# A change to a kernel

A Trainium2 kernel in raw Bass. Each change is traced through the code before it is run; then its result is given, and at the end why.

## The inputs

From the reference program:

~~~python
kernel_name = 'mk_seq_postln_d1_jaxref_r4_e1f632'
~~~

The reference program's inputs, by name, type and shape:

~~~text
L0_attn_X: float32 [8, 1024, 256]
L0_attn_W_Q: float32 [256, 256]
L0_attn_W_K: float32 [256, 256]
L0_attn_W_V: float32 [256, 256]
L0_ffn_w_gate: float32 [704, 256]
L0_ffn_w_up: float32 [704, 256]
L0_ffn_w_down: float32 [256, 704]
~~~

## The kernel

This version passes the check below. Parts that the changes do not touch are left out, as marked.

~~~python
from contextlib import ExitStack
import concourse.bass as bass
from concourse import mybir
F32 = mybir.dt.float32
F32R = mybir.dt.float32r
ALU = mybir.AluOpType
ACT = mybir.ActivationFunctionType
AX_X = mybir.AxisListType.X
NB = 8
L = 1024
D = 256
F = 704
P = 128
QB = 16
NT = L // P
TILES = NB * NT
DH = D // P
CW = 512
FC = 6
FP = FC * P
FH = F // 2
LAST = F - (FC - 1) * P
GAMMA = 0.9
EPS = 1e-5
DTW = 2 * L - P
MAGIC = 2.0 ** 22
SUBNORMAL = 1.5
FLOOR = SUBNORMAL * MAGIC
TIES_DOWN = 1.0 + 2.0 ** -22
MIN_SCALE = 1e-12
LAG = 6
OPEN = 3
WARM = 34
WARM_KEYS = (12, 16)
WARM_VALUES = 5
BLOCKS = 5
LAST_TILE = TILES - 1
R2_BEHIND = 3
SMOOTH = LAST_TILE - 2
FIRST_CROSSING, LAST_CROSSING = 2, LAST_TILE - 1
QUADS = 4
QUAD = P // QUADS
SPLIT = (384, 320)
SPLIT_AT = (0, 384)
PARTS = 3
PART = (240, 240, 224)
PART_AT = (0, 240, 480)
def half_of(b):
    return (b + 1) % 2
def live(i):
    return 0 <= i < TILES
def crosses(i):
    return FIRST_CROSSING <= i <= LAST_CROSSING
def crossing(i):
    return i - FIRST_CROSSING + 1
def wait(eng, sem, value):
    if value > 0:
        eng.wait_ge(sem, value)
def rotation(s):
    b, j = divmod(s, NT)
    if j == 0 and b < NB:
        return 0, 2 * b + 1
    if b < NB - 1 and j in (2, 4, 6):
        return {2: (1, 2 * b + 2), 4: (0, 2 * b + 2), 6: (1, 2 * b + 3)}[j]
    return None
def rotation_count(which, c):
    return 4 * (c // 2) + 2 * (c % 2) + (1 - which) - 3
def values_chunk(s):
    b, j = divmod(s, NT)
    return {3: 2 * b + 2, 7: 2 * b + 3}.get(j) if b < NB - 1 else None
def split_chunk(s):
    b, j = divmod(s, NT)
    return {1: 2 * b + 2, 5: 2 * b + 3}.get(j) if b < NB - 1 else None
def rotation_is_urgent(s):
    return s % NT == NT - 1
def build(nc, x, xt, wq, wk, wv, wg, wu, wd, decay, rope, ident_in, out):
# ... lines 77 to 79 left out
    with ExitStack() as ctx:
        def sb(name, shape, dt=F32):
            return ctx.enter_context(nc.sbuf_tensor(name, shape, dt))
        def sb_before(name, shape):
            with nc.sbuf_tensor(name, shape, F32) as t:
                return t
        def ps(name, shape):
            return ctx.enter_context(nc.psum_tensor(name, shape, F32))
        def sem(name):
            return ctx.enter_context(nc.semaphore(name))
# ... lines 90 to 92 left out
        wgu_l = sb("wgu_l", [P, DH, 2, F], F32R)
        wd_h = sb("wd_h", [P, FC, D], F32R)
        wd_l = sb("wd_l", [P, FC, D], F32R)
        w_first = sb_before("first_gate_up", [P, 2, 2, 2 * D])
# ... lines 97 to 142 left out
        parking = nc.dram_tensor("parking", [2, 2, P, CW], F32, kind="Internal").ap()
        ps_s = ps("ps_s", [P, 2, CW])
        ps_t = ps("ps_t", [P, 2, 4, P])
        ps_g = ps("ps_g", [P, 2, CW])
        ps_oy = ps("ps_oy", [P, 2, CW])
        ps_o = ps_oy[:, 0]
        ps_y = ps_oy[:, 1]
        r1 = ps_o[:, 0:D]
        r1_scratch = ps_o[:, D:2 * D]
# ... lines 152 to 235 left out
        r2_done = sem("r2_done")
        y2_done = sem("y2_done")
# ... lines 238 to 277 left out
        def landed_half(g):
            return landing[:, g, :].rearrange("p (a n i) -> p a n i", a=QUADS, n=NT // 2)
        def keys_by_quad(t):
            return t.rearrange("p n (a i) -> p a n i", a=QUADS)
        def half_of_keys(g):
            return slice(g * NT // 2, (g + 1) * NT // 2)
        def last_probs_at(g):
            return ps_s[:, g].rearrange("p (n q) -> p n q", n=NT // 2)
        def x_magnitude_at(i):
            if i == LAST_TILE:
                return ps_o[:, D:2 * D]
            return ps_s[:, 0, 0:D] if i == LAST_TILE - 1 else ps_y[:, D:2 * D]
        def xqt_at(i):
            return x_magnitude_at(i).rearrange("p (h n) -> p h n", h=DH)
        def gate_up_at(i, r):
            bank = ps_s[:, 1] if r == 2 and i == LAST_TILE - 1 else ps_g[:, r % 2]
            return bank[:, 0:2 * PART[r]].rearrange("p (g n) -> p g n", g=2)
        def last_gate_up_at(r):
            return (ps_g, ps_s)[r][:, :, 0:SPLIT[r]]
        def part(r):
            return slice(PART_AT[r], PART_AT[r] + PART[r])
        last_y = ps_g[:, 1, 0:D]
        last_out = rot_b[:, 0, 0:D]
        last_moments = (rot_b[:, 1, 0:6], rot_b[:, 1, 8:14])
# ... lines 302 to 307 left out
        last_h = [h[:, LAST_TILE % 2, SPLIT_AT[r]:SPLIT_AT[r] + SPLIT[r]] for r in range(2)]
        last_he = (ps_o[:, 0:SPLIT[0]], ps_g[:, 0, 0:SPLIT[1]])
        last_ht_h = xt_h[:].rearrange("p a n -> p (a n)")[:, 0:FP].rearrange("p (c n) -> p c n", c=FC)
        last_ht_l = xt_l[:].rearrange("p a n -> p (a n)")[:, 0:FP].rearrange("p (c n) -> p c n", c=FC)
# ... lines 312 to 316 left out
        ps_t_pair = ps_t[:].rearrange("p a b n -> p a (b n)")
        first_bank = (ps_g[:], ps_s[:], ps_t_pair)
        first_cos = (rot_a[:], h[:, :, 0:CW], prob[:].rearrange("p (a n) -> p a n", a=2))
        first_sin = (rot_b[:], ps_s[:], ps_t_pair)
        first_table = (rope_first[:, 2:4], rope_first[:, 0:2], rope_t[:, 2:4])
        first_v_bank = (ps_g[:], ps_t_pair)
        minus_ident = ht_h[:, 0, :]
        warm = ht_h[:, 1:3, :].rearrange("p a n -> p (a n)")
        def first_turned(t, r, a):
            if r == 1:
                return t[:, 0, a]
            at = half_of(0) * (DH * L) + a * L + (CW if r == 2 else 0)
            return t[:, at:at + CW]
        WG = FC + 3
        w_units = "p (u n) -> p u n"
        w_scale_buffers = (r2, yout, xv, hsc, r2)
        def w_values(m):
            if m == 2:
                return w_last[:]
            return w_first[:, m] if m < 2 else w_down[:, :, (m - 3) * FH:(m - 2) * FH]
        def w_magnitude(m):
            return ps_oy[:, :, 0:CW if m < 3 else FH]
        def w_scale(m, which):
            n = (CW if m < 3 else FH) // QB
            t = w_scale_buffers[m][:]
            if m == 3:
                t = t.rearrange("p a n -> p (a n)")
            return t[:, which * 2 * n:(which + 1) * 2 * n]
        def w_max(m):
            n = 2 * (CW if m < 3 else FH) // QB
            return ps_oy[:, 0, 0:n] if m == 2 else ps_t_pair[:, m % 3, 0:n]
        def w_blocks(t):
            return t.rearrange("p u (n k) -> p u n k", k=QB)
        def w_spread(m, which):
            n = (CW if m < 3 else FH) // QB
            return w_scale(m, which).rearrange(w_units, u=2).unsqueeze(3).to_broadcast([P, 2, n, QB])
        def w_bank(g):
            return ps_g[:, g % 2].rearrange("p (a n) -> p a n", a=4)
        @block.sync
        def _(sp):
            def load_gate_up(m):
                for g, w in enumerate((wg, wu)):
                    sp.dma_start(w_values(m)[:, :, g * D:(g + 1) * D],
                                 w[2 * m * P:2 * (m + 1) * P, :].rearrange("(u p) d -> p u d", p=P))\
                        .then_inc(w_arrived[m], 16)
            def load_last_gate_up():
                for g, w in enumerate((wg, wu)):
                    sp.dma_start(w_values(2)[:, 0, g * D:(g + 1) * D], w[4 * P:5 * P, :]).then_inc(w_arrived[2], 16)
                    sp.dma_start(w_values(2)[0:LAST, 1, g * D:(g + 1) * D], w[5 * P:F, :]).then_inc(w_arrived[2], 16)
            def load_projection(n):
                sp.dma_start(first_w[n].rearrange("p (a n) -> p a n", a=DH),
                             (wk, wq, wv)[n].rearrange("(a p) n -> p a n", p=P)).then_inc(wqkv_arrived[n], 16)
# ... lines 369 to 380 left out
            def load_residual(i):
                if live(i):
                    wait(sp, r1_done, i)
                    sp.dma_start(xres[:], x_tiles[i]).then_inc(xres_in, 16)
# ... lines 385 to 393 left out
            def load_rope(s):
                b, j = divmod(s, NT)
                if j in (1, 5) and b < NB - 1:
                    sp.wait_ge(rotmul_done, 8 * b + (2 if j == 1 else 6))
                    sp.dma_start(rope_t[:], rope[j // 4]).then_inc(rope_in, 16)
            def store(i):
                if live(i):
                    wait(sp, y2_done, i + 1)
                    sp.dma_start(out_tiles[i], yout[:]).then_inc(out_stored, 16)
            def park(i, g):
                if crosses(i):
                    sp.wait_ge(turned_done[g], crossing(i))
                    wait(sp, landed[g], 16 * QUADS * (crossing(i) - 2))
                    sp.dma_start(parking[i % 2, g], turned[:, g, :]).then_inc(parked[g], 16)
# ... lines 408 to 506 left out
        def _(pe):
            def product(dst, terms, last_inc, start=True, stop=True):
                n = len(terms)
                for i, (a_h, a_l, b_h, b_l) in enumerate(terms):
                    pe.matmul(dst, a_h, b_h, start=(start and i == 0), stop=False)
                    pe.matmul(dst, a_h, b_l, start=False, stop=False)
                    mm = pe.matmul(dst, a_l, b_h, start=False, stop=(stop and i == n - 1))
                if last_inc is not None:
                    mm.then_inc(last_inc, 1)
            def transposes(dst, sources, done):
                for i, src in enumerate(sources):
                    r = src.shape[0]
                    mm = pe.transpose(dst[:, i, 0:r], src, ident[0:r, 0:r])
                mm.then_inc(done, 1)
            def project(which, bank, xs, done):
                for m in range(2):
                    cols = slice(which * D + m * P, which * D + (m + 1) * P)
                    product(bank[:, m, :],
                            [(wqkv_h[:, a, cols], wqkv_l[:, a, cols], xs[0][:, a, :], xs[1][:, a, :])
                             for a in range(DH)], done if m == 1 else None)
            def values(bank, xs, done):
                for n in range(4):
                    rows = slice(n * P, (n + 1) * P)
                    product(bank[:, n // 2, (n % 2) * D:(n % 2 + 1) * D],
                            [(xs[0][:, a, rows], xs[1][:, a, rows], wqkv_h[:, a, 2 * D:], wqkv_l[:, a, 2 * D:])
                             for a in range(DH)], done if n % 2 else None)
            def first_values(c):
                bank, xs = first_v_bank[c], first_xt[c]
                for n in range(4):
                    rows = slice(n * P, (n + 1) * P)
                    product(bank[:, n // 2, (n % 2) * D:(n % 2 + 1) * D],
                            [(xs[0][:, a, rows], xs[1][:, a, rows], wqkv_h[:, a, 2 * D:], wqkv_l[:, a, 2 * D:])
                             for a in range(DH)], first_p_done[3 + c] if n % 2 else None, start=n % 2 == 0, stop=n % 2 == 1)
            def first_values_rest(c):
# ... lines 541 to 543 left out
                for n in range(2):
                    mm = pe.matmul(first_v_bank[c][:, n, :], minus_ident,
                                   v_h[:, at + 2 * n * D:at + 2 * (n + 1) * D], start=False, stop=True,
                                   skip_group_check=True)
                mm.then_inc(first_vrest_done[c], 1)
            def unread_products(dst, n):
                for _ in range(n):
                    mm = pe.matmul(dst, warm[:, 0:P], warm, start=True, stop=True)
                return mm
            def first_keys():
                bank, xs = first_bank[0], first_xt[0]
# ... lines 555 to 565 left out
                for m in range(2):
                    for a in range(DH):
                        mm = pe.matmul(bank[:, m, :], wqkv_l[:, a, cols[m]], xs[0][:, a, :], start=False,
                                       stop=a == DH - 1)
                mm.then_inc(first_p_done[0], 1)
            def weight_transposes(g):
                if g < FC:
                    pe.wait_ge(wquant_done, g // 2 + 1)
                    r = LAST if g == FC - 1 else P
                    sources = [w_values(g // 2)[0:r, g % 2, n * P:(n + 1) * P] for n in range(4)]
                else:
                    pe.wait_ge(wquant_done, BLOCKS)
                    sources = [w_down[:, u, c * P:(c + 1) * P] for c in (2 * (g - FC), 2 * (g - FC) + 1)
                               for u in range(2)]
                if g < 2:
                    pe.wait_ge(first_vl_done[0], 1)
                else:
                    pe.wait_ge(wtl_done, g - 1)
                if g in (2, 3):
                    pe.wait_ge(rotmul_done, 2)
                transposes(w_bank(g), sources, wt_done)
            def scores(i, kc):
                if live(i):
                    b, j = divmod(i, NT)
                    if i == 0 and kc == 0:
                        pe.wait_ge(first_kql_done[0], 2)
                        pe.wait_ge(first_kql_done[1], 2)
                    if i == 0 and kc == 1:
                        pe.wait_ge(first_kql_done[2], 2)
                    wait(pe, kql_done, 4 * b - (1 - kc) if j < 4 else 4 * b + 1)
                    wait(pe, exp_done, i)
                    def key(t, a):
                        at = half_of(b) * (DH * L) + a * L + kc * CW
                        return t[:, at:at + CW]
                    cols = slice((j % 4) * P, (j % 4 + 1) * P)
                    product(ps_s[:, kc, :],
                            [(q_h[:, j // 4, a, cols], q_l[:, j // 4, a, cols], key(k_h, a), key(k_l, a))
                             for a in range(DH)], s_done if kc == 1 else None)
            def prob_transposes(i, g):
                wait(pe, decayed, 2 * i + g + 1)
                if i == 0:
                    pe.wait_ge(first_vl_done[1], 1)
                else:
                    pe.wait_ge(ptl_done[g], i)
                if i == LAST_TILE:
                    wait(pe, exp_done, TILES)
                transposes(last_probs_at(g) if i == LAST_TILE else ps_t[:, g],
                           [prob[:, n * P:(n + 1) * P] for n in range(4 * g, 4 * g + 4)], pt_done)
            def over_keys(i, tiles):
                def val(t, n):
                    at = half_of(i // NT) * (NT * D) + n * D
                    return t[:, at:at + D]
                return [(pt_h[:, n, :], pt_l[:, n, :], val(v_h, n), val(v_l, n)) for n in tiles]
            def values_product_first(i):
                if live(i):
                    wait(pe, ptl_done[0], i + 1)
                    wait(pe, vl_done, 2 * (i // NT))
                    wait(pe, x1_done, i)
                    if i == 0:
                        pe.wait_ge(first_vl_done[0], 1)
                        pe.wait_ge(wgrid_done, BLOCKS)
                    product(ps_o[:, 0:D], over_keys(i, range(NT // 2)), o_first_done, stop=False)
            def values_product_second(i):
                if live(i):
                    wait(pe, ptl_done[1], i + 1)
                    product(ps_o[:, 0:D], over_keys(i, range(NT // 2, NT)), o_done, start=False)
            def x1_transposes(i):
                if live(i):
                    wait(pe, xq_done, i + 1)
                    transposes(xqt_at(i), [xv[:, a * P:(a + 1) * P] for a in range(DH)], xqt_done)
            def gate_up(i, r):
                if live(i):
                    wait(pe, xqtl_done, i + 1)
                    if r == 2 and i == LAST_TILE - 1:
                        wait(pe, ptl_done[1], TILES)
                    elif r == 2:
                        wait(pe, h_done, PARTS * i + 1)
                    else:
                        wait(pe, h_done, PARTS * i)
                    if i == 0:
                        pe.wait_ge(wtl_done, FC)
                    product(gate_up_at(i, r),
                            [(xqt_h[:, a, :], xqt_l[:, a, :], wgu_h[:, a, :, part(r)], wgu_l[:, a, :, part(r)])
                             for a in range(DH)], gu_done)
            def h_transposes(i, g):
                if live(i):
                    wait(pe, hq_done, 2 * i + g + 1)
                    h_row = h[:, i % 2, :]
                    transposes(ps_t[:, g], [h_row[:, n * P:(n + 1) * P] for n in range(4)] if g == 0 else
                               [h_row[:, 4 * P:5 * P], h_last[:]], ht_done)
            def down(i):
                if live(i):
                    wait(pe, htl_done, 2 * i + 2)
                    wait(pe, r2_done, i)
                    if i + 1 < LAST_TILE - 1:
                        wait(pe, xqtl_done, i + 2)
                    if i == 0:
                        pe.wait_ge(wtl_done, WG)
                    product(ps_y[:, 0:D], [(ht_h[:, n, :], ht_l[:, n, :], wd_h[:, n, :], wd_l[:, n, :])
                                           for n in range(FC - 1)], None, stop=False)
                    pe.matmul(ps_y[:, 0:D], ht_h[:, FC - 1, :], wd_h[:, FC - 1, :], start=False, stop=False)
                    mm = pe.matmul(ps_y[:, 0:D], ht_h[:, FC - 1, :], wd_l[:, FC - 1, :], start=False, stop=True)
                    if i == LAST_TILE - 3:
                        mm = unused_products(ps_y[:, D:2 * D], 18)
                    mm.then_inc(y_done, 1)
            def unused_products(dst, n):
                for _ in range(n):
                    mm = pe.matmul(dst, wd_h[:, 0, 0:P], wd_h[:, 1, :], start=True, stop=True)
                return mm
            def last_gate_up(r):
                wait(pe, xqtl_done, TILES)
                wait(pe, h_done, PARTS * LAST_TILE - 1 + r)
                for g in range(2):
                    cols = slice(SPLIT_AT[r], SPLIT_AT[r] + SPLIT[r])
                    product(last_gate_up_at(r)[:, g],
                            [(xqt_h[:, a, :], xqt_l[:, a, :], wgu_h[:, a, g, cols], wgu_l[:, a, g, cols])
                             for a in range(DH)], last_gu_done if g == 1 else None)
            def last_h_transposes(r):
                pe.wait_ge(last_hq_done, r + 1)
                wait(pe, htl_done, 2 * LAST_TILE)
                if r == 1:
                    pe.wait_ge(last_hcopy_done, 1)
                h_row = h[:, LAST_TILE % 2, :]
                transposes(ps_t[:, r], [h_last[:] if n == FC - 1 else h_row[:, n * P:(n + 1) * P]
                                        for n in range(3 * r, 3 * r + 3)], last_ht_done)
            def last_down(r):
                pe.wait_ge(last_htl_done, r + 1)
                if r == 0:
                    product(last_y, [(last_ht_h[:, n, :], last_ht_l[:, n, :], wd_h[:, n, :], wd_l[:, n, :])
                                     for n in range(3)], None, stop=False)
                else:
                    product(last_y, [(last_ht_h[:, n, :], last_ht_l[:, n, :], wd_h[:, n, :], wd_l[:, n, :])
                                     for n in range(3, FC - 1)], None, start=False, stop=False)
                    pe.matmul(last_y, last_ht_h[:, FC - 1, :], wd_h[:, FC - 1, :], start=False, stop=False)
                    pe.matmul(last_y, last_ht_h[:, FC - 1, :], wd_l[:, FC - 1, :], start=False, stop=True)\
                        .then_inc(last_y_done, 1)
            def project_next(which, c):
                if c == 1:
                    pe.wait_ge(first_xl_done[1], 1)
                else:
                    pe.wait_ge(xtl_done, c - 1)
                project(which, ps_g, (xt_h, xt_l), k_done if which else q_done)
            def values_next(c):
                pe.wait_ge(xtl_done, c - 1)
                values(ps_g, (xt_h, xt_l), v_done)
            pe.wait_ge(warm_set, 1)
            unread_products(ps_s[:, 0, 0:D], WARM)
            first_keys()
            pe.wait_ge(wqkvl_done, 2)
            project(0, first_bank[1], first_xt[0], first_p_done[1])
            unread_products(ps_t_pair[:, 1, 0:D], WARM_KEYS[0]).then_inc(unread_done, 1)
            pe.wait_ge(first_mul_done[0], 2)
            unread_products(ps_g[:, 0, 0:D], WARM_KEYS[1])
            pe.wait_ge(first_xl_done[1], 1)
            pe.wait_ge(wscale_done, 2)
            project(1, first_bank[2], first_xt[1], first_p_done[2])
            pe.wait_ge(wqkvl_done, 3)
            pe.wait_ge(first_mul_done[0], 2)
            first_values(0)
            pe.wait_ge(first_rot_done[1], 2)
            unread_products(ps_s[:, 0, 0:D], WARM_VALUES)
            first_values_rest(0)
            unread_products(ps_s[:, 0, 0:D], WARM_VALUES)
            pe.wait_ge(ident_arrived, 16)
            weight_transposes(0)
            scores(0, 0)
            weight_transposes(1)
            pe.wait_ge(first_rot_done[2], 2)
            pe.wait_ge(wscale_done, BLOCKS)
            first_values(1)
            scores(0, 1)
            first_values_rest(1)
            pe.wait_ge(wtl_done, 2)
            project_next(0, 1)
            scores(1, 0)
            scores(1, 1)
            weight_transposes(2)
            weight_transposes(3)
            prob_transposes(0, 0)
            prob_transposes(0, 1)
            weight_transposes(4)
            weight_transposes(5)
            values_product_first(0)
            values_product_second(0)
            weight_transposes(6)
            scores(2, 0)
            weight_transposes(7)
            weight_transposes(8)
            scores(2, 1)
            prob_transposes(1, 0)
            prob_transposes(1, 1)
            pe.wait_ge(wtl_done, WG)
            project_next(1, 2)
            def step(s):
                now, one, two, three, four, five, six = (s - lag for lag in range(7))
                j = s % NT
                rot, c_v = rotation(s), values_chunk(s)
                def projection():
                    wait(pe, h_done, PARTS * (four + 1))
                    if s == OPEN:
                        pe.wait_ge(rotmul_done, 4)
                    if rot is not None:
                        project_next(*rot)
                    if c_v is not None:
                        values_next(c_v)
                def projected():
                    if rot is not None:
                        pe.wait_ge(rotmul_done, 2 * rotation_count(*rot) + 2)
                    if c_v is not None:
                        pe.wait_ge(vl_done, c_v - 1)
# ... lines 776 to 841 left out
                    gate_up(three, 1)
                    gate_up(three, 2)
                elif j == 4:
                    scores(now, 0)
                    down(five)
                    projection()
                    scores(now, 1)
                    values_product_first(two)
                    x1_transposes(three)
                    values_product_second(two)
                    projected()
                    gate_up(three, 0)
                    gate_up(three, 1)
                    h_transposes(four, 0)
                    h_transposes(four, 1)
                    gate_up(three, 2)
                elif j == 5:
                    scores(now, 0)
                    down(five)
                    values_product_first(two)
                    values_product_second(two)
                    x1_transposes(three)
                    scores(now, 1)
                    projected()
                    gate_up(three, 0)
                    gate_up(three, 1)
                    h_transposes(four, 0)
                    h_transposes(four, 1)
                    gate_up(three, 2)
                elif j == 6:
                    scores(now, 0)
                    down(five)
                    projection()
                    scores(now, 1)
                    values_product_first(two)
                    x1_transposes(three)
                    values_product_second(two)
                    projected()
                    gate_up(three, 0)
                    gate_up(three, 1)
                    h_transposes(four, 0)
                    h_transposes(four, 1)
                    gate_up(three, 2)
                else:
                    scores(now, 0)
                    scores(now, 1)
                    down(five)
                    projection()
                    values_product_first(two)
                    x1_transposes(three)
                    values_product_second(two)
                    projected()
                    gate_up(three, 0)
                    gate_up(three, 1)
                    h_transposes(four, 0)
                    h_transposes(four, 1)
                    gate_up(three, 2)
            for s in range(OPEN, LAST_TILE):
                step(s)
            last = LAST_TILE
            scores(last, 0)
            down(last - 5)
            values_product_first(last - 2)
            scores(last, 1)
            x1_transposes(last - 3)
            values_product_second(last - 2)
            gate_up(last - 3, 0)
            gate_up(last - 3, 1)
            h_transposes(last - 4, 0)
            h_transposes(last - 4, 1)
            gate_up(last - 3, 2)
            down(last - 4)
            values_product_first(last - 1)
            values_product_second(last - 1)
            x1_transposes(last - 2)
            prob_transposes(last, 0)
            prob_transposes(last, 1)
            gate_up(last - 2, 0)
            gate_up(last - 2, 1)
            gate_up(last - 2, 2)
            h_transposes(last - 3, 0)
            h_transposes(last - 3, 1)
            values_product_first(last)
            values_product_second(last)
            x1_transposes(last - 1)
            down(last - 3)
            gate_up(last - 1, 0)
            gate_up(last - 1, 1)
            gate_up(last - 1, 2)
            h_transposes(last - 2, 0)
            h_transposes(last - 2, 1)
            x1_transposes(last)
            last_gate_up(0)
            last_gate_up(1)
            down(last - 2)
            h_transposes(last - 1, 0)
            h_transposes(last - 1, 1)
            pe.wait_ge(last_h_done, 1)
            down(last - 1)
            unused_products(ps_g[:, 1, D:2 * D], 18)
            last_h_transposes(0)
            last_h_transposes(1)
            last_down(0)
            last_down(1)
        @block.scalar
        def _(act):
            def first_weight_high(n):
                act.wait_ge(wqkv_arrived[n], 16)
                act.copy(wqkv_h[:, :, first_w_at[n]], first_w[n].rearrange("p (a n) -> p a n", a=DH))\
                    .then_inc(wqkvh_done, 1)
            def first_x_high(c):
                act.wait_ge(first_x_arrived[c], 32 if c == 0 else 16)
                nc.scalar.copy(first_xt[c][0], first_x[c]).then_inc(first_xh_done[c], 1)
            def first_rotated_high(r, a):
                act.wait_ge(first_rot_done[r], a + 1)
                nc.scalar.copy(first_turned(q_h if r == 1 else k_h, r, a), first_cos[r][:, a, :])\
                    .then_inc(first_kqh_done[r], 1)
            def first_values_high(c):
                act.wait_ge(first_p_done[3 + c], 2)
                at = half_of(0) * (NT * D) + c * 4 * D
                nc.scalar.copy(v_h[:, at:at + 4 * D], first_v_bank[c].rearrange("p a n -> p (a n)"))\
                    .then_inc(first_vh_done[c], 1)
            def first_values_low(c):
                act.wait_ge(first_vrest_done[c], 1)
                at = half_of(0) * (NT * D) + c * 4 * D
                nc.scalar.copy(v_l[:, at:at + 4 * D], first_v_bank[c].rearrange("p a n -> p (a n)"))\
                    .then_inc(first_vl_done[c], 1)
            def set_minus_ident():
                act.wait_ge(ident_arrived, 16)
                nc.scalar.mul(minus_ident, ident[:], -1.0).then_inc(minus_ident_set, 1)
            def weight_magnitude(m):
                act.wait_ge(wn_done, m + 1)
                wait(act, wgrid_done, m)
                if m == 1:
                    act.wait_ge(wscale_done, 3)
                nc.scalar.activation(w_magnitude(m), w_values(m), ACT.Abs, scale=MAGIC).then_inc(wabs_done, 1)
            def weight_high(g):
                act.wait_ge(wt_done, g + 1)
                if g < FC:
                    r = LAST if g == FC - 1 else P
                    dst = wgu_h[:, :, :, g * P:g * P + r].rearrange("p a g n -> p g a n")
                    src = w_bank(g).rearrange("p (g a) n -> p g a n", g=2)[:, :, :, 0:r]
                else:
                    m = g - FC
                    dst = wd_h[:, 2 * m:2 * m + 2, :].rearrange("p c (a n) -> p c a n", a=2)
                    src = w_bank(g).rearrange("p (c a) n -> p c a n", c=2)
                nc.scalar.copy(dst, src).then_inc(wth_done, 1)
            def new_x_high(c):
                act.wait_ge(q_done, c - 1)
                if c == 2:
                    act.wait_ge(first_p_done[4], 2)
                act.wait_ge(xin_in, 16 * (c - 1))
                nc.scalar.copy(xt_h[:], xin[:]).then_inc(xth_done, 1)
            def rotated_high(which, c):
                b = (c - 1) // 2
                wait(act, rot_done, 2 * rotation_count(which, c) + 2)
                wait(act, s_done, NT * b + (4 if which == 0 and c % 2 == 0 else 0))
                if which:
                    for a in range(DH):
                        at = half_of(c // 2) * (DH * L) + a * L + (c % 2) * CW
                        ins = nc.scalar.copy(k_h[:, at:at + CW], rot_a[:, a, :])
                else:
                    ins = nc.scalar.copy(q_h[:, c % 2], rot_a[:])
                ins.then_inc(kqh_done, 1)
            def new_values_high(c, i):
                wait(act, o_done, NT * (c // 2 - 1))
                wait(act, v_done, 2 * (c - 2) + i + 1)
                at = half_of(c // 2) * (NT * D) + ((c % 2) * 4 + 2 * i) * D
                nc.scalar.copy(v_h[:, at:at + 2 * D], ps_g[:, i, :]).then_inc(vh_done, 1)
            def tanh(i, r):
                if live(i):
                    wait(act, gu_done, PARTS * i + r + 1)
                    wait(act, h_done, PARTS * (i - 1) + r + 1)
                    if i == 0:
                        act.wait_ge(wqkvl_done, 3)
                    nc.scalar.activation(th[:, part(r)], gate_up_at(i, r)[:, 0], ACT.Tanh if i < SMOOTH else ACT.Silu,
                                         scale=0.5 if i < SMOOTH else 1.0).then_inc(tanh_done, 1)
            def probs_high(i, g):
                wait(act, (o_first_done, o_done)[g], i)
                n = i if i < FIRST_CROSSING else FIRST_CROSSING
                wait(act, pt_done, 2 * n + g + 1)
                nc.scalar.copy(pt_h[:, half_of_keys(g), :], last_probs_at(g) if i == LAST_TILE else ps_t[:, g])\
                    .then_inc(pth_done[g], 1)
            def landed_high(i, g):
                if crosses(i):
                    act.wait_ge(landed[g], 16 * QUADS * crossing(i))
                    wait(act, (o_first_done, o_done)[g], i)
                    nc.scalar.copy(keys_by_quad(pt_h[:, half_of_keys(g), :]), landed_half(g)).then_inc(pth_done[g], 1)
            def landed_copied(i):
                if crosses(i):
                    act.wait_ge(landed[1], 16 * QUADS * crossing(i))
                    wait(act, ptl_done[1], i)
                    wait(act, htl_done, 2 * (i - 3) + 2)
                    nc.scalar.copy(keys_by_quad(ps_t[:, 1]), landed_half(1)).then_inc(copied, 1)
            def x_magnitude(i):
                if live(i):
                    wait(act, xn_done, i + 1)
                    if i == LAST_TILE:
# ... lines 1040 to 1047 left out
            def h_magnitude(i):
                if live(i):
                    wait(act, hn_done, i + 1)
                    wait(act, htl_done, 2 * i)
                    if crosses(i + 2):
                        wait(act, ptl_done[1], i + 3)
                    nc.scalar.activation(he, h[:, i % 2, 0:F], ACT.Abs, scale=MAGIC).then_inc(habs_done, 1)
            def x1_high(i):
                if live(i):
                    wait(act, xqt_done, i + 1)
                    wait(act, gu_done, PARTS * i)
                    nc.scalar.copy(xqt_h[:], xqt_at(i)).then_inc(xqth_done, 1)
# ... lines 1060 to 1073 left out
            def r1_mean(i):
                if live(i):
                    wait(act, r1_done, i + 1)
                    wait(act, x1_done, i)
                    nc.scalar.activation(r1_scratch, r1, ACT.Identity, scale=-1.0 / D,
                                         accum_out=nm[:, 0:1]).then_inc(nm1_done, 1)
            def r1_squares(i):
                if live(i):
                    wait(act, nm1_done, i + 1)
                    wait(act, ve_done, i)
                    nc.scalar.activation(r1_scratch, r1, ACT.Square, bias=nm[:, 0:1],
                                         accum_out=sq[:, 0:1]).then_inc(sq1_done, 1)
            def first_norm(i):
                if live(i):
                    wait(act, nb_done, i + 1)
                    wait(act, r2_done, i - 3)
                    nc.scalar.activation(x1[:, i % 4, :], r1, ACT.Identity, bias=nb[:, 0:1],
                                         scale=rs[:, 0:1]).then_inc(x1_done, 1)
            def r2_mean(i):
                if live(i):
                    wait(act, r2_done, i + 1)
                    wait(act, nb_done, i + R2_BEHIND if i else 0)
                    nc.scalar.activation(x1[:, i % 4, :], r2[:], ACT.Identity, scale=-1.0 / D,
                                         accum_out=nm[:, 1:2]).then_inc(nm2_done, 1)
            def r2_squares(i):
                if live(i):
                    wait(act, nm2_done, i + 1)
                    nc.scalar.activation(x1[:, i % 4, :], r2[:], ACT.Square, bias=nm[:, 1:2],
                                         accum_out=sq[:, 1:2]).then_inc(sq2_done, 1)
            def output(i):
                if live(i):
                    wait(act, sq2_done, i + 1)
                    wait(act, nb_done, i + 1 + R2_BEHIND)
                    wait(act, out_stored, 16 * i)
                    nc.scalar.activation(yout[:], r2[:], ACT.Identity, bias=nb[:, 1:2],
                                         scale=rs[:, 1:2]).then_inc(y2_done, 1)
            def h_high(i, g):
                if live(i):
                    wait(act, y_done, i)
                    wait(act, ht_done, 2 * i + g + 1)
                    lo, hi = ((0, 4), (4, FC))[g]
                    nc.scalar.copy(ht_h[:, lo:hi, :], ps_t[:, g, 0:hi - lo]).then_inc(hth_done, 1)
            def last_tanh(r):
                act.wait_ge(last_gu_done, r + 1)
                nc.scalar.activation(last_th[r], last_gate_up_at(r)[:, 0], ACT.Silu)\
                    .then_inc(last_tanh_done, 1)
            def last_h_magnitude(r):
                act.wait_ge(last_hn_done, r + 1)
                if r == 0:
                    wait(act, xqtl_done, TILES)
                else:
                    act.wait_ge(last_h_done, 1)
                nc.scalar.activation(last_he[r], last_h[r], ACT.Abs, scale=MAGIC).then_inc(last_habs_done, 1)
            def last_h_high(r):
                act.wait_ge(last_ht_done, r + 1)
                nc.scalar.copy(last_ht_h[:, 3 * r:3 * r + 3, :], ps_t[:, r, 0:3]).then_inc(last_hth_done, 1)
# ... lines 1130 to 1431 left out
        def _(dve):
            tt = nc.vector.tensor_tensor
            stt = nc.vector.scalar_tensor_tensor
            def blocks(t):
                return t.rearrange("p (n k) -> p n k", k=QB)
            def first_weight_low(n):
                dve.wait_ge(wqkvh_done, n + 1)
                tt(wqkv_l[:, :, first_w_at[n]], first_w[n].rearrange("p (a n) -> p a n", a=DH),
                   wqkv_h[:, :, first_w_at[n]].bitcast(F32), ALU.subtract).then_inc(wqkvl_done, 1)
            def first_x_low():
                dve.wait_ge(first_xh_done[0], 1)
                tt(first_xt[0][1], first_x[0], first_xt[0][0].bitcast(F32), ALU.subtract)\
                    .then_inc(first_xl_done[0], 1)
# ... lines 1445 to 1455 left out
            def first_turn(r, a):
                dve.wait_ge(first_mul_done[r], 2)
                tt(first_cos[r][:, a, :], first_cos[r][:, a, :], first_sin[r][:, 1 - a, :],
                   ALU.add if a else ALU.subtract).then_inc(first_rot_done[r], 1)
            def weight_max(m):
# ... lines 1461 to 1470 left out
                nc.vector.tensor_reduce(w_max(m).rearrange(w_units, u=2), w_blocks(w_values(m)), AX_X, ALU.max,
                                        apply_absolute_value=True).then_inc(wmax_done, 1)
            def weight_scales(m):
                dve.wait_ge(wmax_done, m + 1)
                nc.vector.tensor_scalar(w_scale(m, 1), w_max(m), TIES_DOWN / 6.0, MIN_SCALE, ALU.mult, ALU.max)
                nc.vector.tensor_scalar(w_scale(m, 0), w_max(m), 1.0 / (6.0 * TIES_DOWN), MIN_SCALE / TIES_DOWN,
                                        ALU.mult, ALU.max).then_inc(wscale_done, 1)
            def weight_reciprocals(m):
                dve.wait_ge(wscale_done, m + 1)
                nc.vector.reciprocal(w_scale(m, 1), w_scale(m, 1)).then_inc(winv_done, 1)
            def weight_shift(m):
                dve.wait_ge(wabs_done, m + 1)
                stt(out=w_values(m), in0=w_magnitude(m), scalar=FLOOR, in1=w_values(m), op0=ALU.max,
                    op1=ALU.add).then_inc(wshift_done, 1)
            def weight_grid(m):
                dve.wait_ge(wshift_done, m + 1)
                stt(out=w_values(m), in0=w_magnitude(m), scalar=FLOOR, in1=w_values(m), op0=ALU.max,
                    op1=ALU.subtract).then_inc(wgrid_done, 1)
            def weight_low(g):
                dve.wait_ge(wth_done, g + 1)
                if g < FC:
                    r = LAST if g == FC - 1 else P
                    dst = wgu_l[:, :, :, g * P:g * P + r].rearrange("p a g n -> p g a n")
                    hi = wgu_h[:, :, :, g * P:g * P + r].rearrange("p a g n -> p g a n")
                    src = w_bank(g).rearrange("p (g a) n -> p g a n", g=2)[:, :, :, 0:r]
                else:
                    m = g - FC
                    dst = wd_l[:, 2 * m:2 * m + 2, :].rearrange("p c (a n) -> p c a n", a=2)
                    hi = wd_h[:, 2 * m:2 * m + 2, :].rearrange("p c (a n) -> p c a n", a=2)
                    src = w_bank(g).rearrange("p (c a) n -> p c a n", c=2)
                tt(dst, src, hi.bitcast(F32), ALU.subtract).then_inc(wtl_done, 1)
            def rot_mul(which, c, i):
                n = rotation_count(which, c)
# ... lines 1504 to 1509 left out
                tab = rope_t[:, 2 * which + i, :].unsqueeze(1).to_broadcast([P, 2, CW])
                tt((rot_a, rot_b)[i][:], ps_g[:], tab, ALU.mult).then_inc(rotmul_done, 1)
            def v_low(c, i):
                wait(dve, vh_done, 2 * (c - 2) + i + 1)
                at = half_of(c // 2) * (NT * D) + ((c % 2) * 4 + 2 * i) * D
                ins = tt(v_l[:, at:at + 2 * D], ps_g[:, i, :], v_h[:, at:at + 2 * D].bitcast(F32), ALU.subtract)
                if i == 1:
                    ins.then_inc(vl_done, 1)
            def block_max(src, sc, done):
                nc.vector.tensor_reduce(sc[:, 2, :], blocks(src), AX_X, ALU.max,
                                        apply_absolute_value=True).then_inc(done, 1)
            def block_scales(sc, done, which=0):
                nc.vector.tensor_scalar(sc[:, 0, :], sc[:, 2, :], TIES_DOWN / 6.0, MIN_SCALE * TIES_DOWN, ALU.mult,
                                        ALU.max, accum_out=unread[:, which:which + 1]).then_inc(done, 1)
            def reciprocals(sc, done):
                nc.vector.reciprocal(sc[:, 1, :], sc[:, 0, :]).then_inc(done, 1)
            def gated(i, r):
                if live(i) and i < SMOOTH:
                    wait(dve, tanh_done, PARTS * i + r + 1)
                    stt(out=th[:, part(r)], in0=th[:, part(r)], scalar=1.0, in1=gate_up_at(i, r)[:, 0],
                        op0=ALU.add, op1=ALU.mult).then_inc(silu_done, 1)
# ... lines 1531 to 1544 left out
            def h_max(i):
                if live(i):
                    wait(dve, h_done, PARTS * (i + 1))
                    wait(dve, hq_done, 2 * i)
                    if i == 0:
                        dve.wait_ge(wquant_done, BLOCKS)
                    block_max(h[:, i % 2, 0:F], hsc, hmax_done)
            def h_scales(i):
                if live(i):
                    wait(dve, hmax_done, i + 1)
                    block_scales(hsc, hscale_done)
            def h_reciprocals(i):
                if live(i):
                    wait(dve, hscale_done, i + 1)
                    reciprocals(hsc, hinv_done)
            def h_shift(i):
                if live(i):
                    hv = h[:, i % 2, 0:F]
                    wait(dve, habs_done, i + 1)
                    stt(out=hv, in0=he, scalar=FLOOR, in1=hv, op0=ALU.max, op1=ALU.add).then_inc(hshift_done, 1)
            def h_grid(i):
                if live(i):
                    hv = h[:, i % 2, 0:F]
                    wait(dve, hshift_done, i + 1)
                    stt(out=hv, in0=he, scalar=FLOOR, in1=hv, op0=ALU.max, op1=ALU.subtract).then_inc(hgrid_done, 1)
# ... lines 1570 to 1579 left out
            def probs_low(i, g):
                dve.wait_ge(pth_done[g], i + 1)
                keys = half_of_keys(g)
                tt(pt_l[:, keys, :], last_probs_at(g) if i == LAST_TILE else ps_t[:, g],
                   pt_h[:, keys, :].bitcast(F32), ALU.subtract).then_inc(ptl_done[g], 1)
            def turn(i, g):
                if crosses(i):
                    dve.wait_ge(decayed, 2 * i + g + 1)
                    wait(dve, parked[g], 16 * (crossing(i) - 1))
                    nc.vector.transpose(turned[:, g, :].rearrange("p (c n q) -> p n c q", c=QUADS, n=NT // 2),
                                        prob[:, g * CW:(g + 1) * CW]).then_inc(turned_done[g], 1)
# ... lines 1591 to 1598 left out
            def x_shift(i):
                if live(i):
                    wait(dve, xabs_done, i + 1)
                    stt(out=xv[:], in0=x_magnitude_at(i), scalar=FLOOR, in1=xv[:], op0=ALU.max,
                        op1=ALU.add).then_inc(xshift_done, 1)
            def x_grid(i):
                if live(i):
                    wait(dve, xshift_done, i + 1)
                    stt(out=xv[:], in0=x_magnitude_at(i), scalar=FLOOR, in1=xv[:], op0=ALU.max, op1=ALU.subtract)\
                        .then_inc(xgrid_done, 1)
            def xqt_low(i):
                if live(i):
                    wait(dve, xqth_done, i + 1)
                    tt(xqt_l[:], xqt_at(i), xqt_h[:].bitcast(F32), ALU.subtract).then_inc(xqtl_done, 1)
            def row_inverse(i):
                if live(i):
                    if i < OPEN or i == LAST_TILE:
                        wait(dve, r1_done, i)
                    wait(dve, exp_done, i + 1)
                    nc.vector.reciprocal(rinv[:], esum[:, i % 2:i % 2 + 1]).then_inc(rinv_done, 1)
            def row_max(i):
                if live(i):
                    wait(dve, s_done, i + 1)
                    wait(dve, exp_done, i - 1)
                    nc.vector.tensor_reduce(nmax[:, i % 2:i % 2 + 1], ps_s[:].rearrange("p a n -> p (a n)"), AX_X,
                                            ALU.max, negate=True).then_inc(max_done, 1)
            def first_residual(i):
                if live(i):
                    wait(dve, rinv_done, i + 1)
                    wait(dve, xres_in, 16 * (i + 1))
                    wait(dve, o_done, i + 1)
                    stt(out=r1, in0=r1, scalar=rinv[:, 0:1], in1=xres[:],
                        op0=ALU.mult, op1=ALU.add).then_inc(r1_done, 1)
            def second_residual(i):
                if live(i):
                    wait(dve, y_done, i + 1)
                    wait(dve, y2_done, i)
                    tt(r2[:], ps_y[:, 0:D], x1[:, i % 4, :], ALU.add).then_inc(r2_done, 1)
            def x_max(i):
                if live(i):
                    wait(dve, x1_done, i + 1)
                    wait(dve, xq_done, i)
                    block_max(x1[:, i % 4, :], xsc, xmax_done)
            def x_scales(i):
                if live(i):
                    wait(dve, xmax_done, i + 1)
                    block_scales(xsc, xscale_done, 1)
            def x_reciprocals(i):
                if live(i):
                    wait(dve, xscale_done, i + 1)
                    reciprocals(xsc, xinv_done)
            def last_moments_of(n, src, done):
                dve.wait_ge(done[0], done[1])
                nc.vector.bn_stats(last_moments[n], src).then_inc(last_stats_done, 1)
                dve.wait_ge(last_stats_done, n + 1)
                nc.vector.bn_aggr(last_mean[n], last_moments[n]).then_inc(last_mean_done, 1)
            def last_first_norm():
                dve.wait_ge(last_rs_done, 1)
                nc.vector.tensor_scalar(x1[:, LAST_TILE % 4, :], r1, last_mean[0][:, 0:1], last_rs[0],
                                        ALU.subtract, ALU.mult).then_inc(x1_done, 1)
            def last_silu(r):
                gu = last_gate_up_at(r)
                dve.wait_ge(last_tanh_done, r + 1)
                wait(dve, ht_done, 2 * (LAST_TILE - 1))
                tt(last_h[r], last_th[r], gu[:, 1], ALU.mult).then_inc(last_h_done, 1)
            def last_h_scales(r):
                dve.wait_ge(last_h_done, r + 1)
                block_max(last_h[r], last_scales[r], last_hmax_done)
                dve.wait_ge(last_hmax_done, r + 1)
                block_scales(last_scales[r], last_hscale_done)
                dve.wait_ge(last_hscale_done, r + 1)
                reciprocals(last_scales[r], last_hinv_done)
# ... lines 1671 to 1686 left out
            def last_second_residual():
                dve.wait_ge(last_y_done, 1)
                wait(dve, y2_done, LAST_TILE)
                tt(r2[:], last_y, x1[:, LAST_TILE % 4, :], ALU.add).then_inc(last_r2_done, 1)
            def last_output():
                dve.wait_ge(last_rs_done, 2)
                nc.vector.tensor_scalar(last_out, r2[:], last_mean[1][:, 0:1], last_rs[1],
                                        ALU.subtract, ALU.mult).then_inc(last_out_done, 1)
# ... lines 1695 to 2120 left out
        def _(pool):
            tt = nc.gpsimd.tensor_tensor
            def blocks(t):
                return t.rearrange("p (n k) -> p n k", k=QB)
            def first_x_low():
                pool.wait_ge(first_xh_done[1], 1)
                tt(first_xt[1][1], first_x[1], first_xt[1][0].bitcast(F32), ALU.subtract)\
                    .then_inc(first_xl_done[1], 1)
            def first_turn(a):
                pool.wait_ge(first_mul_done[0], 2)
                tt(first_cos[0][:, a, :], first_cos[0][:, a, :], first_sin[0][:, 1 - a, :],
                   ALU.add if a else ALU.subtract).then_inc(first_rot_done[0], 1)
            def first_rotated_low(r, a):
                pool.wait_ge(first_kqh_done[r], a + 1)
                tt(first_turned(q_l if r == 1 else k_l, r, a), first_cos[r][:, a, :],
                   first_turned(q_h if r == 1 else k_h, r, a).bitcast(F32), ALU.subtract)\
                    .then_inc(first_kql_done[r], 1)
            def weight_units(m):
                pool.wait_ge(winv_done, m + 1)
                v = w_values(m)
                tt(w_blocks(v), w_blocks(v), w_spread(m, 1), ALU.mult).then_inc(wn_done, 1)
            def weight_values(m):
# ... lines 2143 to 2150 left out
                tt(w_blocks(v), w_blocks(v), w_spread(m, 0), ALU.mult).then_inc(wquant_done, 1)
            def times_scale(dst, src, sc, which, first=0):
                n, at = src.shape[1] // QB, first // QB
                return tt(blocks(dst), blocks(src), sc[:, which, at:at + n].unsqueeze(2).to_broadcast([P, n, QB]),
                          ALU.mult)
            def doubled(src, sc):
                twice = [P, 2, LAST // QB, QB]
                return tt(h_last[:].rearrange("p (u n k) -> p u n k", u=2, k=QB),
                          blocks(src).unsqueeze(1).to_broadcast(twice),
                          sc.unsqueeze(1).unsqueeze(3).to_broadcast(twice), ALU.mult)
            def rotate(which, c, a):
                wait(pool, rotmul_done, 2 * rotation_count(which, c) + 2)
                tt(rot_a[:, a, :], rot_a[:, a, :], rot_b[:, 1 - a, :], ALU.add if a else ALU.subtract)\
                    .then_inc(rot_done, 1)
# ... lines 2165 to 2173 left out
            def new_x_low(c):
                wait(pool, xth_done, c - 1)
                tt(xt_l[:], xin[:], xt_h[:].bitcast(F32), ALU.subtract).then_inc(xtl_done, 1)
            def h_units(i):
                if live(i):
                    hv = h[:, i % 2, 0:F]
                    wait(pool, hinv_done, i + 1)
                    times_scale(hv, hv, hsc, 1).then_inc(hn_done, 1)
# ... lines 2182 to 2191 left out
            def x_quantised(i):
                if live(i):
                    wait(pool, xgrid_done, i + 1)
                    times_scale(xv[:], xv[:], xsc, 0).then_inc(xq_done, 1)
# ... lines 2196 to 2202 left out
            def norm_columns(i):
                return slice(0 if live(i) and i < LAST_TILE else 1, 2 if live(i - R2_BEHIND) else 1)
# ... lines 2205 to 2220 left out
            def norm_shift(i):
                if i >= 0:
                    at = norm_columns(i)
                    wait(pool, rs_done, i + 1)
                    tt(nb[:, at], nm[:, at], rs[:, at], ALU.mult).then_inc(nb_done, 1)
# ... lines 2226 to 2232 left out
            def decay_half(i, g):
                if live(i):
                    wait(pool, exp_done, i + 1)
                    lo = L - P - P * (i % NT) + g * CW
                    keys = slice(g * CW, (g + 1) * CW)
                    tt(prob[:, keys], prob[:, keys], decay_t[:, lo:lo + CW], ALU.mult).then_inc(decayed, 1)
            def last_inverse(n):
                pool.wait_ge(last_mean_done, n + 1)
                nc.gpsimd.tensor_scalar(last_ve[n], last_mean[n][:, 1:2], 1.0, EPS, ALU.mult, ALU.add)                    .then_inc(last_ve_done, 1)
                pool.wait_ge(last_ve_done, n + 1)
                tt(last_rs[n], last_ve[n], mhalf[:, 0:1], ALU.pow).then_inc(last_rs_done, 1)
            def last_h_units(r):
                pool.wait_ge(last_hinv_done, r + 1)
                times_scale(last_h[r], last_h[r], last_scales[r], 1).then_inc(last_hn_done, 1)
# ... lines 2247 to 2484 left out
    return decay, np.ascontiguousarray(rope), np.eye(P, dtype=f)
def kernel(L0_attn_X, L0_attn_W_Q, L0_attn_W_K, L0_attn_W_V, L0_ffn_w_gate, L0_ffn_w_up, L0_ffn_w_down):
# ... lines 2487 to 2489 left out
    def even_then_odd(w):
        w = np.asarray(w)
        return np.ascontiguousarray(np.concatenate([w[:, 0::2], w[:, 1::2]], axis=1))
# ... lines 2493 to 2507 left out
    args = [nc.dram_tensor(n, a.shape, mybir.dt.from_np(a.dtype), kind="ExternalInput").ap()
            for n, a in arrays.items()]
    out = nc.dram_tensor("out", arrays["x"].shape, F32, kind="ExternalOutput").ap()
# ... lines 2511 to 2514 left out
~~~

## The check

Each version is built for the chip and then run in the instruction-level simulator with its race detector on. The run must end, and the outputs must be finite and agree with the reference within bounds. A version can fail by a data race, a semaphore race, a deadlock, NaN or inf, wrong values, a read of memory that it has not written, or a refusal by the build. The simulator fills memory that was never written with NaN and refuses most reads of bytes that still belong to an earlier tile.

## Change 1, to the kernel above

~~~diff
--- before.py
+++ after.py
@@ -665,8 +665,6 @@
                                            for n in range(FC - 1)], None, stop=False)
                     pe.matmul(ps_y[:, 0:D], ht_h[:, FC - 1, :], wd_h[:, FC - 1, :], start=False, stop=False)
                     mm = pe.matmul(ps_y[:, 0:D], ht_h[:, FC - 1, :], wd_l[:, FC - 1, :], start=False, stop=True)
-                    if i == LAST_TILE - 3:
-                        mm = unused_products(ps_y[:, D:2 * D], 18)
                     mm.then_inc(y_done, 1)
             def unused_products(dst, n):
                 for _ in range(n):
@@ -937,10 +935,13 @@
             h_transposes(last - 1, 0)
             h_transposes(last - 1, 1)
             pe.wait_ge(last_h_done, 1)
+            unused_products(ps_g[:, 1, D:2 * D], 12)
             down(last - 1)
-            unused_products(ps_g[:, 1, D:2 * D], 18)
+            unused_products(ps_g[:, 1, D:2 * D], 9)
             last_h_transposes(0)
+            unused_products(ps_g[:, 1, D:2 * D], 4)
             last_h_transposes(1)
+            unused_products(ps_g[:, 1, D:2 * D], 4)
             last_down(0)
             last_down(1)
         @block.scalar
~~~

### Trace

1. The hunks, in order.
   - Hunk 1: in `down(i)`, the branch `if i == LAST_TILE - 3: mm = unused_products(ps_y[:, D:2 * D], 18)` goes. It touches `ps_y` columns 256 to 511 and which matmul carries `y_done` for tile 60.
   - Hunk 2a: 12 products into `ps_g[:, 1, D:2 * D]` are added between `pe.wait_ge(last_h_done, 1)` and `down(last - 1)`.
   - Hunk 2b: the 18 products after `down(last - 1)` become 9.
   - Hunk 2c: 4 are added after `last_h_transposes(0)` and 4 after `last_h_transposes(1)`, all into the same half of `ps_g` bank 1.

2. Hunk 1, increment count. LAST_TILE = 128/... must be computed: NT = 8, TILES = 64, so LAST_TILE = 63 and the tile concerned is 60. Without the branch, `mm` is the matmul with `wd_l[:, FC - 1, :]`, `stop=True`, and `mm.then_inc(y_done, 1)` still runs once. Waits such as `wait(dve, y_done, i + 1)` see the same totals. That matmul is the last to write `ps_y[:, 0:D]`, and the Trainium skill's TensorE page says matmuls complete in program order, so `y_done` still means a complete sum.

3. Hunk 1, lost writes. Does anything read `ps_y[:, D:2 * D]` expecting the removed products? That half is `x_magnitude_at(i)` for tiles up to 61; tile 62 uses `ps_s[:, 0, 0:D]` and tile 63 uses `ps_o[:, D:2 * D]`. `down(last - 3)` is issued after `x1_transposes(last - 1)`, beyond the last use of that half, which `gate_up(last - 2, ...)` has already passed by waiting on `xqtl_done`. No reader in the printed lines takes the dummy result. The dummy's `start=True` also cleared bank bits, but `down(61)` opens with its own `start=True`. Nothing depended on it.

4. Hunk 2a, operands. `unused_products` multiplies `wd_h[:, 0, 0:P]` [128,128] by `wd_h[:, 1, :]` [128,256] into 256 fp32 columns, within one 2 KiB bank. Chunks 0 and 1 of `wd_h` were filled at the start (`wtl_done` to WG before `down(0)`). The function is defined in the same block, so the name resolves.

5. Hunk 2a, the live data. `last_gate_up_at(0)` is `ps_g[:, :, 0:384]`, so bank 1 holds the up values in columns 0 to 383, overlapping 256 to 383 of the new destination. Could the dummies destroy up values still to be read? The reader is `last_silu(0)`: `tt(last_h[r], last_th[r], gu[:, 1], ALU.mult).then_inc(last_h_done, 1)`. The dummies sit after `pe.wait_ge(last_h_done, 1)`. The printed increments of that semaphore are the two `last_silu` calls; the caller's order is left out, but `last_h_scales(r)` and `last_h_magnitude(1)` use r + 1 and 1 consistently with r = 0 first. That wait closes the read.

6. Other users of bank 1. Gate values for r = 0 lie in bank 0, read by `last_tanh(0)`, which precedes `last_silu(0)` through `last_tanh_done`. Tile 62's part 1 used bank 1, but `last_gate_up(0)` waited `h_done` at 3·63 − 1 = 188, that is parts 0 and 1 of tile 62. `last_he[1]` is `ps_g[:, 0, 0:320]`, written by ScalarE perhaps at the same time as the dummies: bank 0 against bank 1. The PSUM page keys collisions by bank and quadrant, so these two are separate. `last_gate_up(1)` is in `ps_s`.

7. Hunks 2b and 2c, accumulation. `last_y` is `ps_g[:, 1, 0:D]`, the same bank, and a `start=True` matmul clears bits over the whole bank. Does any dummy fall between `last_down(0)` and `last_down(1)`? The order is transposes(0), 4, transposes(1), 4, `last_down(0)`, `last_down(1)`. The last dummy precedes the opening `start=True` of `last_down(0)`, so its partial sum survives to the `start=False` half. Each dummy has `stop=True`, and the `last_gate_up(0)` groups were closed.

8. Waits. The new matmuls carry no wait or increment. `down(last - 1)` and `last_h_transposes(1)` start later on the same queue, but nothing feeding `last_h_done` or `last_hcopy_done` needs a dummy. `last_second_residual` reads bank 1 only after `last_y_done`, raised after every dummy. No cycle arises. The bodies of `last_h_grid` and `last_h_quantised` are left out; the magnitude operands `last_he` are outside bank 1.

9. Weighing. The riskiest new access is the group of 12 over the up columns 256 to 383; `pe.wait_ge(last_h_done, 1)` directly above it closes that. No fault remains, and the forecast is that the version passes.

Verdict before the run: it passes the check (chance of passing: 95 in 100).

### Result

The version passed the check.

## Why change 1 passed

A near version failed with a data race:

~~~text
PsumBankConflict: PSUM bank conflict (core 0): DVE READ(ps_oy) and the earlier PE WRITE(ps_oy) both use PSUM bank 7, partitions 0-31, and nothing orders them: the earlier instruction is PE instruction #5934 and engine DVE is only synchronized with PE instructions through #5920.
Prior Instruction I-8905 :  PE Matmult out=[dt.float32@ps_oy_set+768:[[1024, 128], [1, 256]]] in=[dt.float32r@wd_h_set+256:[[1536, 128], [1, 256]], dt.float32r@wd_h_set:[[1536, 128], [1, 128]]] start_tensor_calc=True stop_tensor_calc=True tile_size=(128, 128) tile_position=(0, 0) 
[cut]
~~~

From that version to this one:

~~~diff
--- before.py
+++ after.py
@@ -667,7 +667,8 @@
                     mm = pe.matmul(ps_y[:, 0:D], ht_h[:, FC - 1, :], wd_l[:, FC - 1, :], start=False, stop=True)
                     mm.then_inc(y_done, 1)
-            def unused_products(n):
+            def unused_products(dst, n):
                 for _ in range(n):
-                    pe.matmul(ps_y[:, D:2 * D], wd_h[:, 0, 0:P], wd_h[:, 1, :], start=True, stop=True)
+                    mm = pe.matmul(dst, wd_h[:, 0, 0:P], wd_h[:, 1, :], start=True, stop=True)
+                return mm
             def last_gate_up(r):
                 wait(pe, xqtl_done, TILES)
@@ -932,12 +933,14 @@
             last_gate_up(1)
             down(last - 2)
-            unused_products(14)
             h_transposes(last - 1, 0)
             h_transposes(last - 1, 1)
             pe.wait_ge(last_h_done, 1)
-            unused_products(12)
+            unused_products(ps_g[:, 1, D:2 * D], 12)
             down(last - 1)
+            unused_products(ps_g[:, 1, D:2 * D], 9)
             last_h_transposes(0)
+            unused_products(ps_g[:, 1, D:2 * D], 4)
             last_h_transposes(1)
+            unused_products(ps_g[:, 1, D:2 * D], 4)
             last_down(0)
             last_down(1)
~~~

The near version broke by a dummy product that shared a PSUM bank with a VectorE read, with nothing ordering the two. In the near version, `unused_products(14)` wrote `ps_y[:, D:2 * D]` straight after `down(last - 2)`, whose final matmul raises `y_done`. `second_residual(i)` waits for exactly that and reads `ps_y[:, 0:D]`, the same bank. The message fits: PE #5934 is 14 instructions beyond #5920, the last one the DVE was synchronized with, so the pair is likely the fourteenth product and `second_residual(61)`.

Here that group is gone and every remaining `unused_products` call goes to `ps_g[:, 1, D:2 * D]`, a different bank. The up values there (columns 0 to 383 of bank 1) are read by `last_silu(0)`, which increments `last_h_done`; `pe.wait_ge(last_h_done, 1)` stands before the first new product. Later dummies precede `last_down(0)`, which opens `last_y` with `start=True`, and `last_second_residual` waits for `last_y_done`.

The old branch in `down` also wrote `ps_y[:, D:2 * D]`, but `mm` became its last product, so `y_done` covered it. The rule, that different engines' accesses to one bank and quadrant need an order, is in the message and on the PSUM page.

On a chip. No chip run of this version is shown, and a pass in the simulator leaves that open.

The trace in hindsight. The forecast was right. Step 5 decided it: `pe.wait_ge(last_h_done, 1)` orders the new products after the read of the up values; steps 6 and 7 cover the bank's other users and the start of `last_y`. The trace did not test the dummies against `second_residual`, the reader that the near version's message likely names; in this version no `unused_products` call writes `ps_y`, so that pair does not arise. Step 5 relied on `last_silu` call order in left-out lines, and step 8 on unseen bodies of `last_h_grid` and `last_h_quantised`; the pass is consistent with both.

To carry over. When filler matmuls are added or moved, check which other engine reads or writes the destination's bank and quadrant after the last semaphore raised before them, even if the columns differ; the two need an order, for example the increment that it waits for follows the filler or, as with `pe.wait_ge(last_h_done, 1)` here, TensorE waits before the filler for that access to be done; otherwise that bank and quadrant must be free.
